# A change to a kernel

A Trainium2 kernel in raw Bass. Each change is traced through the code before it is run; then its result is given, and at the end why.

## The inputs

From the reference program:

~~~python
kernel_name = 'mk_gnn_resnorm_d4_gnn_r32_f2e241'
~~~

The reference program's inputs, by name, type and shape:

~~~text
x: float32 [3125, 128]
src: int32 [100000]
dst: int32 [100000]
L0_gnn_W: float32 [128, 128]
L0_gnn_b: float32 [128]
L0_gnn_a: float32 []
L1_gnn_W1_l: float32 [128, 128]
L1_gnn_b1: float32 [128]
L1_gnn_W1_r: float32 [128, 128]
L1_gnn_W2_l: float32 [128, 128]
L1_gnn_b2: float32 [128]
L1_gnn_W2_r: float32 [128, 128]
L2_gnn_weight: float32 [4, 128, 128]
L2_gnn_w_ih: float32 [384, 128]
L2_gnn_w_hh: float32 [384, 128]
L2_gnn_b_ih: float32 [384]
L2_gnn_b_hh: float32 [384]
L3_gnn_ctx: float32 [1, 64]
L3_gnn_W1: float32 [128, 128]
L3_gnn_b1: float32 [128]
L3_gnn_W2: float32 [128, 128]
L3_gnn_b2: float32 [128]
L3_gnn_Wg: float32 [64, 128]
L3_gnn_bg: float32 [128]
L3_gnn_Wb: float32 [64, 128]
~~~

## The kernel

This version passes the check below. Parts that the changes do not touch are left out, as marked.

~~~python
from contextlib import ExitStack
import concourse.bass as bass
from concourse import mybir
F32 = mybir.dt.float32
F16 = mybir.dt.float16
BF16 = mybir.dt.bfloat16
I32 = mybir.dt.int32
ALU = mybir.AluOpType
ACT = mybir.ActivationFunctionType
AX = mybir.AxisListType
D = 128
P = 125
N = 3125
NC = N // P
E = 100000
EC = E // P
W = 20
WC = NC * W
NWIN = -(-N // W)
LASTW = N - (NWIN - 1) * W
K = 4
RING = 2
ECP = EC + K
WP = (NWIN + 1) // 2
EP, EJ = 100, 8
BIG = 1024.0
HALF = 0.5
ROUND = 12582912.0
# ... lines 29 to 34 stand in the diff
def build(nc, x_d, src_d, dst_d, w0_d, b0_d, a_d, w1l_d, b1_d, w1r_d, w2l_d, b2_d, w2r_d,
          gw_d, wih_d, whh_d, bih_d, bhh_d, ctx_d, w31_d, b31_d, w32_d, b32_d, wg_d, bg_d, wb_d, out_d):
    cm_s = nc.dram_tensor("chunk_bounds", [2, EC], F32, kind="Internal").ap()
    tab_s = nc.dram_tensor("window_table", [WP * 8], I32, kind="Internal").ap()
    wt_s = nc.dram_tensor("weights_turned", [4, D, D], F32, kind="Internal").ap()
    whh_s = nc.dram_tensor("whh_turned", [D, 3 * D], F32, kind="Internal").ap()
    wc_s = nc.dram_tensor("gate_weights", [4, D, 3 * D], F32, kind="Internal").ap()
    rows_s = nc.dram_tensor("gate_rows", [2, D], F32, kind="Internal").ap()
    x2_s = nc.dram_tensor("x2", [N, D], F32, kind="Internal").ap()
# ... lines 44 to 51 stand in the diff
            assert off % 4 == 0 and off + count * size <= ARENA, (off, count)
            words = -(-count * size // 4)
            v = arena[0:parts, off // 4:off // 4 + words]
            return (v if dt == F32 else v.bitcast(dt))[:, 0:count]
        O_XT, O_PA, O_PB, O_AG = 0, 12512, 31712, 44512
# ... lines 57 to 69 stand in the diff
        T = at(O_W + 1536, CPB * D, F32, P).rearrange("p (c f) -> p c f", f=D)
        WCG = at(O_W, 3 * D)
        WHH = at(O_W + 1536, 3 * D)
        O_P3 = O_PA + 12800
        GR = at(O_XS, CPB * P)
        GZ = at(O_U, CPB * P)
        GT = at(O_P3, CPB * P)
        NX = at(O_P3 + 2000, CPB * P)
        Y = at(O_P3 + 4000, CPB * D, F32, P).rearrange("p (c f) -> p c f", f=D)
        ident = at(O_ID, D)
# ... lines 80 to 86 stand in the diff
        mv = small["mv"][0:P].rearrange("p (c t) -> p c t", t=2)
# ... lines 88 to 94 stand in the diff
        LR = at(8832, RING * K * 128, F16, P)
        MR = at(10880, RING * K * WC, F16, P)
        KR = at(26880, RING * K, F16, P)
        WT = at(26896, NWIN, F32, P)
        ZZ = at(27524, 128, F16, P)
# ... lines 100 to 113 left out
        TBI = at(43240, 8, I32, WP)
        WR = at(O_AG, 14 * D)
        TW = at(0, 14 * D)
        WCT = at(10880, 12 * D)
        row = at(51680, 4 * D, F32, 1)
# ... lines 119 to 135 stand in the diff
            return P * b * CPB, P * chunks_of(b)
        plan = {}
        total = {}
        def event(name, key, inc=1):
            total[name] = total.get(name, 0) + inc
            plan[(name,) + key] = total[name]
        for s, (kind, pin, pout) in enumerate(STAGES):
            if kind != "prep":
                event("stage_w", (s,), 16 * {"gcn0": 2, "sage1": 3, "sage2": 3, "gru": 2, "gru_last": 2, "gcn1": 2, "gcn2": 3}[kind])
# ... lines 145 to 151 stand in the diff
                if kind != "prep":
                    own += ["agg_done", "ag_ready", "dense_done"]
                if kind in ("gcn0", "sage1", "sage2", "gcn1", "gcn2"):
                    own += ["dense_free", "u_ready"]
                if kind in ("prep", "gru_last"):
# ... lines 157 to 165 left out
                if kind == "gru_last":
                    own += ["tn_free"]
                if kind in ("gcn0", "sage2", "gru_last", "gcn2"):
                    own += ["var_ready", "sd_ready"]
                if pout is not None:
                    own += ["parts_done"]
# ... lines 172 to 180 stand in the diff
            keys = [(name, t, c) for t in range(s + 1) for c in range(NB) if (t, c) < (s, b)]
            for k in reversed(keys):
# ... lines 183 to 189 stand in the diff
                sp.dma_start(WR[:, k * D:(k + 1) * D], w).then_inc(S["weights_in"], 16)
            sp.dma_start(WR[:, 4 * D:7 * D].rearrange("p (g i) -> p g i", g=3),
                         wih_d.rearrange("(g p) i -> p g i", p=D)).then_inc(S["weights_in"], 16)
            sp.dma_start(WR[:, 7 * D:10 * D].rearrange("p (g i) -> p g i", g=3),
                         whh_d.rearrange("(g p) i -> p g i", p=D)).then_inc(S["weights_in"], 16)
            sp.dma_start(WR[:, 10 * D:14 * D].rearrange("p (l i) -> p l i", l=4),
                         gw_d.rearrange("l p i -> p l i")).then_inc(S["weights_in"], 16)
# ... lines 197 to 202 stand in the diff
            sp.dma_start(gb[:, 0:3], bih_d.rearrange("(g p) -> p g", p=D), allow_slow_non_contiguous=True).then_inc(S["weights_in"], 16)
            sp.dma_start(gb[:, 3:6], bhh_d.rearrange("(g p) -> p g", p=D), allow_slow_non_contiguous=True).then_inc(S["weights_in"], 16)
            sp.dma_start(ab, a_d.rearrange("(a b) -> a b", a=1).to_broadcast([P, 1])).then_inc(S["weights_in"], 16)
            sp.wait_ge(S["turned_kept"], 4)
            sp.dma_start(wt_s.rearrange("k p i -> p k i"),
                         TW[:, 0:4 * D].rearrange("p (k i) -> p k i", k=4)).then_inc(S["wc_kept"], 16)
            sp.dma_start(whh_s, TW[:, 7 * D:10 * D]).then_inc(S["wc_kept"], 16)
            sp.wait_ge(S["wc_done"], 4)
            sp.dma_start(wc_s.rearrange("l p i -> p l i"),
                         WCT.rearrange("p (l i) -> p l i", l=4)).then_inc(S["wc_kept"], 16)
            sp.wait_ge(S["wc_kept"], 48)
            sp.dma_start(ei, src_d.rearrange("(p f) -> p f", p=EP)).then_inc(S["sources_in"], 16)
            sp.wait_ge(S["rows_done"], 1)
            sp.dma_start(rows_s, row[:, 2 * D:4 * D]).then_inc(S["rows_kept"], 16)
            sp.wait_ge(S["dve_step"], step_at["bounds"])
            sp.dma_start(cm_s.rearrange("t (p j) -> p t j", p=EP),
# ... lines 219 to 232 stand in the diff
            for s, (kind, pin, pout) in enumerate(STAGES):
                if kind != "prep":
                    v = before("dense_done", s, 0)
# ... lines 236 to 238 left out
                    if v:
                        sp.wait_ge(S["parts_done"], v)
# ... lines 241 to 253 left out
                if kind == "gcn1":
                    sp.dma_start(WA, w31_d).then_inc(q, 16)
                    sp.dma_start(BB, b31_d.rearrange("(a k) -> a k", a=1).to_broadcast([P, D])).then_inc(q, 16)
                if kind == "gcn2":
                    sp.dma_start(WA, w32_d).then_inc(q, 16)
                    sp.dma_start(WB[0:P], rows_s[0:1, :].to_broadcast([P, D])).then_inc(q, 16)
                    sp.dma_start(BB, rows_s[1:2, :].to_broadcast([P, D])).then_inc(q, 16)
# ... lines 261 to 291 stand in the diff
            pool.wait_ge(S["consts"], 1)
            pool.affine_select(out=ident, in_=ident, compare_op=ALU.not_equal, fill=1.0, base=0,
                               pattern=[[-1, D]], channel_multiplier=1).then_inc(S["consts"], 1)
            pool.iota(WT, [[W * NC, NWIN]], base=0, channel_multiplier=0,
# ... lines 296 to 301 stand in the diff
            pool.memset(KEY[:, EC:ECP], -1.0).then_inc(S["consts"], 1)
            pool.wait_ge(S["rows_mm"], 1)
            pool.memset(LO[:, EC:ECP], -1.0).then_inc(S["consts"], 1)
            pool.wait_ge(S["keys_turned"], 4)
            pool.wait_ge(S["dve_step"], step_at["bounds"])
            pool.iota(CI, [[1, EC]], base=0, channel_multiplier=0,
# ... lines 308 to 314 stand in the diff
            made = {}
            def step(ins, name=None):
                if name is None:
                    n[0] += 1
                    ins.then_inc(S["dve_step"], 1)
                    dve.wait_ge(S["dve_step"], n[0])
                else:
                    made[name] = made.get(name, 0) + 1
                    ins.then_inc(S[name], 1)
                    dve.wait_ge(S[name], made[name])
            dve.wait_ge(S["edges_in"], 16)
# ... lines 326 to 330 left out
            dve.tensor_reduce(CM[:, 0:EJ], dwv, AX.X, ALU.max)
            step(dve.tensor_reduce(CM[:, EJ:2 * EJ], dwv, AX.X, ALU.min))
            step(dve.scalar_tensor_tensor(df, dw, float(WC - W), df, ALU.mult, ALU.add))
            step(dve.tensor_copy(dw, df))
            assert n[0] == step_at["bounds"]
# ... lines 336 to 341 stand in the diff
            step(dve.tensor_scalar(eh, eh, ROUND, None, ALU.add))
            step(dve.tensor_scalar(eh, eh, ROUND, None, ALU.subtract))
            step(dve.scalar_tensor_tensor(es, eh, -float(P), ef, ALU.mult, ALU.add))
            step(dve.scalar_tensor_tensor(dw, eh, float(W), dw, ALU.mult, ALU.add))
            assert n[0] == step_at["keyd"]
            dve.wait_ge(S["gate_done"], 1)
            step(dve.tensor_tensor(row[:, 3 * D:4 * D], row[:, 2 * D:3 * D], row[:, D:2 * D], ALU.mult))
            dve.tensor_tensor(row[:, 3 * D:4 * D], row[:, 3 * D:4 * D], ps[7][0:1, D:2 * D],
                              ALU.add).then_inc(S["rows_done"], 1)
            for g in range(4):
# ... lines 352 to 354 left out
                if g == 2:
                    dve.wait_ge(S["rows_mm"], 1)
                if g == 0:
# ... lines 358 to 364 stand in the diff
            for q in range(2):
                step(dve.tensor_scalar(TMP, CI, -1.0, BIG, ALU.mult, ALU.add))
                step(dve.scalar_tensor_tensor(TMP, CB[:, 0:EC], WID[:, q:q + 1], TMP, ALU.is_ge, ALU.mult))
                step(dve.tensor_reduce(WM[:, q:q + 1], TMP, AX.X, ALU.max))
                step(dve.tensor_scalar(TMP, CI, 1.0, None, ALU.add))
# ... lines 370 to 376 left out
            step(dve.tensor_scalar(WM[:, 4:6], WM[:, 4:6], ROUND, None, ALU.add))
            step(dve.tensor_scalar(WM[:, 4:6], WM[:, 4:6], ROUND, None, ALU.subtract))
            dve.tensor_scalar(WM[:, 4:6], WM[:, 4:6], 1.0, None, ALU.max)
            step(dve.memset(TBI, 0))
# ... lines 381 to 386 stand in the diff
            dve.reg_mov(done, 0)
            regs = [dve.alloc_register("dve_first"), dve.alloc_register("dve_count")]
            with dve.Fori(0, NWIN) as w:
                dve.load(regs, TAB[0:1, bass.ds(w * 4, 2)])
                dve.reg_mov(chunk, regs[0])
                count = dve.snap(regs[1], min_val=1, max_val=EC // K)
                with dve.Fori(0, count) as _i:
                    c = dve.snap(chunk, min_val=0, max_val=EC - 1)
                    t = dve.snap(done, min_val=0, max_val=1 << 20)
                    slot = t & (RING - 1)
                    dve.wait_ge(S["hot_free"], t + 1)
                    rel = KR[:, bass.ds(slot * K, K)]
                    dve.tensor_scalar(rel, KEY[:, bass.ds(c, K)], WT[:, bass.ds(w, 1)], HALF,
                                      ALU.subtract, ALU.mult).then_inc(S["key_rel"], 1)
                    dve.tensor_tensor(LR[:, bass.ds(slot * (K * 128), P * K)].rearrange("p (a b) -> p a b", b=K),
                                      iotax[:, 0:P, :],
                                      LO[:, bass.ds(c, K)].rearrange("p (a b) -> p a b", a=1).broadcast_to([P, P, K]),
                                      ALU.is_equal).then_inc(S["hot_ready"], 1)
                    dve.wait_ge(S["key_rel"], t + 1)
                    dve.tensor_tensor(MR[:, bass.ds(slot * (K * WC), WC * K)].rearrange("p (a b) -> p a b", b=K),
                                      iotax,
                                      rel.rearrange("p (a b) -> p a b", a=1).broadcast_to([P, WC, K]),
                                      ALU.is_equal).then_inc(S["hot_ready"], 1)
                    dve.reg_add(done, done, 1)
                    dve.reg_add(chunk, chunk, K)
            dve.wait_ge(S["deg_mm"], 1)
            deg = ps[7][0:P, 0:NC]
            step(dve.tensor_scalar(s1, deg, 1.0, None, ALU.max))
# ... lines 415 to 421 stand in the diff
            def evac(s, b):
                kind = STAGES[s][0]
                if kind not in ("gcn0", "gcn1", "gcn2"):
                    return
                o_, m = cols(b)
                wait("agg_done", val("agg_done", s, b))
# ... lines 428 to 434 stand in the diff
            def each(m, fn, name=None):
                for j in range(m):
                    ins = fn(j)
                step(ins, name)
            def norm(s, b, v, m, name=None):
                each(m, lambda j: dve.bn_stats(st[:, j, :], v[:, j, :]))
                each(m, lambda j: dve.bn_aggr(mv[:, j, :], st[:, j, :]))
                step(dve.tensor_scalar(rs[:, 0:m], mv[:, 0:m, 1], EPS, None, ALU.add), "var_ready")
                wait("sd_ready", val("sd_ready", s, b))
# ... lines 444 to 478 stand in the diff
                    wait("dense_done", val("dense_done", s, b))
                if kind in ("gcn0", "gcn1"):
                    each(m, lambda j: dve.scalar_tensor_tensor(u[:, j, :], d0[:, j, :], own(dinv, j), BB,
                                                               ALU.mult, ALU.add), "dense_free")
                if kind == "gcn0":
                    step(dve.tensor_scalar(t, u, 0.0, ab[:, 0:1], ALU.min, ALU.mult))
                    step(dve.scalar_tensor_tensor(u, u, 0.0, t, ALU.max, ALU.add))
                    wait("rx_in", val("rx_in", s, b))
                    step(dve.tensor_tensor(u, u, RX[:, 0:m, :], ALU.add), "rx_free")
                    norm(s, b, u, m, "u_ready")
                    split2(u, cs, pout)
                if kind in ("sage1", "sage2"):
                    step(dve.tensor_tensor(u, d1, bb, ALU.add))
                    each(m, lambda j: dve.scalar_tensor_tensor(u[:, j, :], d0[:, j, :], own(s1, j), u[:, j, :],
# ... lines 493 to 513 stand in the diff
                    norm(s, b, u, m, "u_ready")
                if kind.startswith("gru"):
                    o_, q = cols(b)
                    r, z, g_, nx = GR[:, 0:q], GZ[:, 0:q], GT[:, 0:q], NX[:, 0:q]
                    wait("r_ready", val("r_ready", s, b))
                    step(dve.scalar_tensor_tensor(r, ps[5][:, 0:q], gb[:, 5:6], r, ALU.add, ALU.mult))
                    wait("z_ready", val("z_ready", s, b))
                    step(dve.tensor_tensor(r, r, ps[4][:, 0:q], ALU.add), "pre_n")
                    wait("n_ready", val("n_ready", s, b))
                    step(dve.tensor_tensor(g_, XT[:, o_:o_ + q], r, ALU.subtract))
                    step(dve.tensor_tensor(g_, g_, z, ALU.mult))
                    wait("tn_done", before("tn_done", s, b))
                    wait("nx_copied", before("nx_copied", s, b))
                    step(dve.tensor_tensor(nx, r, g_, ALU.add), "nx_ready")
                    wait("tn_done", val("tn_done", s, b))
# ... lines 529 to 531 left out
                    else:
                        wait("rx_in", val("rx_in", s, b))
                        y = Y[:, 0:m, :]
                        step(dve.scalar_tensor_tensor(y, y, 2.0, tn, ALU.mult, ALU.add), "tn_free")
                        norm(s, b, y, m)
                        each(m, lambda j: dve.tensor_scalar(y[:, j, :], y[:, j, :], own(dinv, j), None, ALU.mult), "u_ready")
                        split2(y, cs, pout)
            for s in range(NS):
# ... lines 540 to 544 left out
                for b in range(NB):
                    if b + 1 < NB:
                        evac(s, b + 1)
# ... lines 548 to 554 stand in the diff
                    i = pe.transpose(ps[g][:, (k % 4) * D:(k % 4 + 1) * D], WR[:, k * D:(k + 1) * D], ident)
                i.then_inc(S["weights_turned"], 1)
            pe.matmul(ps[7][0:1, 0:D], ctxc, WGB[:, 0:D], start=True, stop=True)
            pe.matmul(ps[7][0:1, D:2 * D], ctxc, WGB[:, D:2 * D], start=True, stop=True).then_inc(S["rows_mm"], 1)
            pe.wait_ge(S["turned_kept"], 4)
            for l in range(4):
                pe.matmul(ps[l][:, 0:3 * D], TW[:, (10 + l) * D:(11 + l) * D], TW[:, 4 * D:7 * D],
                          start=True, stop=True).then_inc(S["wc_mm"], 1)
            for g in range(4):
                if g == 0:
                    pe.wait_ge(S["dve_step"], step_at["keyd"])
# ... lines 566 to 572 left out
            pe.wait_ge(S["tab_back"], 16)
            pe.wait_ge(S["wc_done"], 4)
            done = pe.alloc_register("pe_steps_done")
            pe.reg_mov(done, 0)
            pe.sem_inc(S["hot_free"], RING)
            regs = [pe.alloc_register("pe_first"), pe.alloc_register("pe_count")]
            def window(w, bank):
# ... lines 580 to 608 stand in the diff
                    pe.wait_ge(S[name], v)
# ... lines 610 to 622 stand in the diff
                                      stop=k == NC - 1 and q == len(pin) - 1)
                i.then_inc(S["agg_done"], 1)
            def dense(s, b):
                kind = STAGES[s][0]
                o_, m = cols(b)
                if b == 0:
                    wait("stage_w", val("stage_w", s))
                wait("ag_ready", val("ag_ready", s, b))
                wait("dense_free", before("dense_free", s, b))
                wait("pre_n", before("pre_n", s, b))
                if kind.startswith("gru"):
                    xt = XT[:, o_:o_ + m]
                    if STAGES[s - 1][0] == "gru":
                        wait("nx_copied", val("nx_copied", s - 1, b))
                    else:
                        wait("xt_ready", val("xt_ready", s - 1, b))
# ... lines 639 to 643 left out
                else:
                    if kind.startswith("sage"):
                        wait("xs_ready", val("xs_ready", s, b))
# ... lines 647 to 651 left out
            def turn(s, b):
                kind = STAGES[s][0]
                if kind.startswith("gru"):
                    wait("nx_ready", val("nx_ready", s, b))
                    prev = (s, b - 1) if b else (s - 1, NB - 1)
                    if STAGES[prev[0]][0] == "gru":
                        wait("parts_done", val("parts_done", *prev))
                    elif b:
                        wait("tn_free", val("tn_free", *prev))
                    for j in range(chunks_of(b)):
                        i = pe.transpose(ps[6][0:P, j * D:(j + 1) * D], NX[:, j * P:(j + 1) * P], ident)
                    i.then_inc(S["tn_done"], 1)
# ... lines 664 to 684 stand in the diff
                act.wait_ge(S["weights_turned"], g + 1)
                m = (4 if g < 3 else 2) * D
                act.activation(TW[:, 4 * g * D:4 * g * D + m], ps[g][:, 0:m], ACT.Copy).then_inc(S["turned_kept"], 1)
            for l in range(4):
                act.wait_ge(S["wc_mm"], l + 1)
                act.activation(WCT[:, 3 * D * l:3 * D * (l + 1)], ps[l][:, 0:3 * D], ACT.Copy).then_inc(S["wc_done"], 1)
            act.wait_ge(S["gate_pre"], 1)
            act.activation(row[:, 2 * D:3 * D], row[:, 2 * D:3 * D], ACT.Sigmoid).then_inc(S["gate_done"], 1)
# ... lines 693 to 706 stand in the diff
            def evac(s, b):
                kind = STAGES[s][0]
                if kind not in ("sage1", "sage2", "gru", "gru_last"):
                    return
                o_, m = cols(b)
                wait("dense_done", before("dense_done", s, b))
                if kind.startswith("sage"):
                    if b == 0:
                        wait("rx_free", total["rx_free"])
                    wait("xt_ready", val("xt_ready", s - 1, b))
# ... lines 717 to 723 stand in the diff
                    o_, m = cols(b)
                    wait("tf_done", val("tf_done", s, b))
                    act.activation(XT[:, o_:o_ + m], ps[7][:, 0:m], ACT.Copy).then_inc(S["xt_ready"], 1)
            def gates(s, b):
                kind = STAGES[s][0]
                o_, q = cols(b)
# ... lines 730 to 736 stand in the diff
                    act.activation(GR[:, 0:q], ps[2][:, 0:q], ACT.Sigmoid, bias=gb[:, 0:1]).then_inc(S["r_ready"], 1)
                    act.activation(GZ[:, 0:q], ps[3][:, 0:q], ACT.Sigmoid, bias=gb[:, 1:2]).then_inc(S["z_ready"], 1)
                    wait("pre_n", val("pre_n", s, b))
                    act.activation(GR[:, 0:q], GR[:, 0:q], ACT.Tanh, bias=gb[:, 2:3]).then_inc(S["n_ready"], 1)
                if kind == "gru":
                    wait("nx_ready", val("nx_ready", s, b))
                    act.activation(XT[:, o_:o_ + q], NX[:, 0:q], ACT.Copy).then_inc(S["nx_copied"], 1)
                if kind in ("gcn0", "sage2", "gru_last", "gcn2"):
                    wait("var_ready", val("var_ready", s, b))
                    act.activation(rs[:, 0:m], rs[:, 0:m], ACT.Sqrt).then_inc(S["sd_ready"], 1)
            for b in range(NB):
                keep_turned(0, b)
            for s in range(1, NS):
                evac(s, 0)
# ... lines 751 to 759 stand in the diff
        'L2_gnn_b_hh', 'L3_gnn_ctx', 'L3_gnn_W1', 'L3_gnn_b1', 'L3_gnn_W2', 'L3_gnn_b2', 'L3_gnn_Wg', 'L3_gnn_bg',
        'L3_gnn_Wb']
_OUT = ((N, D), "float32")
# ... lines 763 to 778 left out
~~~

## The check

Each version is built for the chip and then run in the instruction-level simulator with its race detector on. The run must end, and the outputs must be finite and agree with the reference within bounds. A version can fail by a data race, a semaphore race, a deadlock, NaN or inf, wrong values, a read of memory that it has not written, or a refusal by the build. The simulator fills memory that was never written with NaN and refuses most reads of bytes that still belong to an earlier tile.

## Change 1, to the kernel above

~~~diff
--- before.py
+++ after.py
@@ -29,6 +29,7 @@
 CPB = 4
 NB = -(-NC // CPB)
 SCALE = 4096.0
+ROWB = 11.5
 EPS = 1e-5
 def chunks_of(b):
     return min(CPB, NC - CPB * b)
@@ -44,8 +45,9 @@
     with ExitStack() as ctx:
         def sem(name):
             return ctx.enter_context(nc.semaphore(name))
-        AT = ctx.enter_context(nc.sbuf_tensor("counts", [P, NC, N], F16))
-        ARENA = 55296
+        ATX = ctx.enter_context(nc.sbuf_tensor("counts", [P + 1, NC, N], F16))
+        AT = ATX[0:P]
+        ARENA = 56576
         arena = ctx.enter_context(nc.sbuf_tensor("arena", [128, ARENA // 4], F32))
         def at(off, count, dt=F32, parts=128):
             size = 2 if dt in (F16, BF16) else 4
@@ -57,13 +59,13 @@
         O_XS, O_U, O_W = 46528, 48576, 50624
         O_ID, O_SM = 54208, 54720
         XT = at(O_XT, N)
-        PA = [at(O_PA + 6400 * k, NC * D, BF16, P).rearrange("p (c f) -> p c f", f=D) for k in range(3)]
-        PAh = [at(O_PA + 6400 * k, NC * D, F16, P).rearrange("p (c f) -> p c f", f=D) for k in range(2)]
-        PBh = [at(O_PB + 6400 * k, NC * D, F16, P).rearrange("p (c f) -> p c f", f=D) for k in range(2)]
+        PA = [at(O_PA + 6400 * k, NC * D, F16, P).rearrange("p (c f) -> p c f", f=D) for k in range(2)]
+        PB = [at(O_PB + 6400 * k, NC * D, F16, P).rearrange("p (c f) -> p c f", f=D) for k in range(2)]
         AG = at(O_AG, CPB * P)
         XS = at(O_XS, CPB * P)
         RX = at(O_XS, CPB * D, F32, P).rearrange("p (c f) -> p c f", f=D)
-        U = at(O_U, CPB * D, F32, P).rearrange("p (c f) -> p c f", f=D)
+        U2 = [at(o, CPB * D, F32, P).rearrange("p (c f) -> p c f", f=D) for o in (O_U, O_PA + 12800)]
+        XALL = at(O_PB, NC * D, F32, P).rearrange("p (c f) -> p c f", f=D)
         WA = at(O_W, D)
         WB = at(O_W + 512, D)
         BB = at(O_W + 1024, D, F32, P)
@@ -80,7 +82,7 @@
         o = O_SM
         small = {}
         for name, cnt in (("dinv", NC), ("s1", NC), ("sd", NC), ("mv", 2 * CPB), ("rs", CPB), ("ab", 1),
-                          ("gb", 6), ("st", 6 * CPB)):
+                          ("gb", 6), ("st", 6 * CPB), ("sq", 3), ("mx", 3), ("sc", 3), ("si", 3), ("bd", 3), ("bc", 2)):
             small[name] = at(o, cnt)
             o += cnt * 4
         dinv, s1, sd = (small[k][0:P] for k in ("dinv", "s1", "sd"))
@@ -88,7 +90,12 @@
         st = small["st"][0:P].rearrange("p (c t) -> p c t", t=6)
         rs, ab = small["rs"][0:P], small["ab"][0:P]
         gb = small["gb"]
+        sq, mx, sc, si, bd, bc = (small[k] for k in ("sq", "mx", "sc", "si", "bd", "bc"))
         ones = at(o, 2, F16, P)
+        W31R = at(42496, D)
+        SQT = at(43520, D)
+        XE = at(10880, NC * D, F32, P)
+        DEGR = at(0, N, F16, NC)
         iotax = at(0, WC * K, F16, P).rearrange("p (n k) -> p n k", k=K)
         KEY = at(4000, ECP, F32, P)
         LO = at(7216, ECP, F16, P)
@@ -119,17 +126,17 @@
         ctxc = at(53728, 1, F32, 64)
         WGB = at(7216, 2 * D, F32, 64)
         ps = [ctx.enter_context(nc.psum_tensor(f"bank{i}", [128, 512], F32)) for i in range(8)]
-        names = ("weights_in edges_in sources_in consts weights_turned turned_kept wc_mm wc_done wc_kept rows_mm gate_pre "
+        names = ("x_in x_early sums_ready max_ready deg_in sums_done max_done bounds_root scales_ready weights_in edges_in sources_in consts weights_turned turned_kept wc_mm wc_done wc_kept rows_mm gate_pre "
                  "gate_done rows_done rows_kept dve_step keys_turned keys_kept cm_stored cm_back tab_stored "
-                 "tab_back key_rel hot_ready hot_free win_done win_kept deg_mm deg_plus deg_root stage_w rx_in "
+                 "tab_back pool_step key_rel hot_ready hot_free win_done win_kept deg_mm deg_plus deg_root stage_w rx_in "
                  "rx_free parts_done agg_done ag_ready dense_done dense_free xs_ready xt_ready u_ready tn_done "
-                 "tn_free tf_done sd_ready var_ready r_ready z_ready pre_n n_ready nx_ready nx_copied x2_stored "
-                 "out_stored").split()
+                 "tn_free tf_done sd_ready var_ready r_ready z_ready pre_n n_ready nx_ready nx_copied x2_stored0 "
+                 "x2_stored1 out_stored0 out_stored1").split()
         S = {n: sem(n) for n in names}
         block = ctx.enter_context(nc.Block())
-        STAGES = [("prep", None, PA), ("gcn0", PA, PBh), ("sage1", PBh, PA), ("sage2", PA, PBh),
-                  ("gru", PBh, PAh[0:2]), ("gru", PAh[0:2], PBh), ("gru", PBh, PAh[0:2]),
-                  ("gru_last", PAh[0:2], PBh), ("gcn1", PBh, PA), ("gcn2", PA, None)]
+        STAGES = [("prep", None, PA), ("gcn0", PA, PB), ("sage1", PB, PA), ("sage2", PA, PB),
+                  ("gru", PB, PA), ("gru", PA, PB), ("gru", PB, PA),
+                  ("gru_last", PA, PB), ("gcn1", PB, PA), ("gcn2", PA, None)]
         NS = len(STAGES)
         gru_no = {4: 0, 5: 1, 6: 2, 7: 3}
         def cols(b):
@@ -145,7 +152,7 @@
             for b in range(NB):
                 k = (s, b)
                 own = []
-                if kind in ("prep", "gcn0", "gru_last"):
+                if kind in ("gcn0", "gru_last"):
                     event("rx_in", k, 16)
                 if kind == "gcn0":
                     own += ["rx_free"]
@@ -172,9 +179,9 @@
                 for n in own:
                     event(n, k)
                 if kind == "sage2":
-                    event("x2_stored", k, 16)
+                    event(f"x2_stored{b % 2}", k, 16)
                 if kind == "gcn2":
-                    event("out_stored", k, 16)
+                    event(f"out_stored{b % 2}", k, 16)
         def val(name, s, b=None):
             return plan[(name, s) if b is None else (name, s, b)]
         def before(name, s, b):
@@ -183,7 +190,7 @@
                 if k in plan:
                     return plan[k]
             return None
-        step_at = {"bounds": 7, "keyd": 13, "table": 35}
+        step_at = {"bounds": 7, "keyd": 15, "table": 37}
         @block.sync
         def _(sp):
             for k, w in enumerate((w1l_d, w1r_d, w2l_d, w2r_d)):
@@ -197,6 +204,9 @@
             sp.dma_start(WGB[:, 0:D], wg_d).then_inc(S["weights_in"], 16)
             sp.dma_start(WGB[:, D:2 * D], wb_d).then_inc(S["weights_in"], 16)
             sp.dma_start(ctxc, ctx_d.rearrange("a k -> k a")).then_inc(S["weights_in"], 16)
+            sp.dma_start(W31R, w31_d).then_inc(S["weights_in"], 16)
+            sp.dma_start(bc[:, 0:1], b1_d.rearrange("(p a) -> p a", a=1)).then_inc(S["weights_in"], 16)
+            sp.dma_start(bc[:, 1:2], b31_d.rearrange("(p a) -> p a", a=1)).then_inc(S["weights_in"], 16)
             sp.dma_start(row[:, 0:D], bg_d.rearrange("(a k) -> a k", a=1)).then_inc(S["weights_in"], 16)
             sp.dma_start(row[:, D:2 * D], b32_d.rearrange("(a k) -> a k", a=1)).then_inc(S["weights_in"], 16)
             sp.dma_start(di, dst_d.rearrange("(p f) -> p f", p=EP)).then_inc(S["edges_in"], 16)
@@ -219,14 +229,17 @@
                          CM.rearrange("p (t j) -> p t j", t=2)).then_inc(S["cm_stored"], 16)
             sp.wait_ge(S["cm_stored"], 16)
             sp.wait_ge(S["keys_kept"], 4)
+            sp.dma_start(XE.rearrange("p (c f) -> p c f", f=D), x_d.rearrange("(c p) f -> p c f", p=P)).then_inc(S["x_early"], 16)
             for t in range(2):
                 sp.dma_start(CB[:, t * EC:(t + 1) * EC], cm_s[t:t + 1, :].to_broadcast([WP, EC])).then_inc(S["cm_back"], 16)
             sp.wait_ge(S["dve_step"], step_at["table"])
             sp.dma_start(tab_s.rearrange("(p k) -> p k", p=WP), TBI).then_inc(S["tab_stored"], 16)
             sp.wait_ge(S["tab_stored"], 16)
             sp.dma_start(TAB, tab_s.rearrange("(a k) -> a k", a=1)).then_inc(S["tab_back"], 16)
-            sp.wait_ge(S["wc_kept"], 48)
+            sp.dma_start(XALL, x_d.rearrange("(c p) f -> p c f", p=P)).then_inc(S["x_in"], 16)
             sp.wait_ge(S["rows_kept"], 16)
+            sp.wait_ge(S["win_kept"], 2 + NWIN)
+            sp.dma_start(DEGR, ATX[P:P + 1].rearrange("p c d -> p (c d)")).then_inc(S["deg_in"], 16)
             xv = x_d.rearrange("(c p) f -> p c f", p=P)
             x2v = x2_s.rearrange("(c p) f -> p c f", p=P)
             ov = out_d.rearrange("(c p) f -> p c f", p=P)
@@ -261,31 +274,26 @@
                 for b in range(NB):
                     n = chunks_of(b)
                     cs = slice(CPB * b, CPB * b + n)
-                    if kind in ("prep", "gcn0", "gru_last"):
-                        if kind == "prep" and b == 0:
-                            sp.wait_ge(S["deg_mm"], 1)
-                        if kind == "prep" and b:
-                            sp.wait_ge(S["u_ready"], val("u_ready", s, b - 1))
-                        if kind == "gcn0":
-                            if b:
-                                sp.wait_ge(S["rx_free"], val("rx_free", s, b - 1))
-                            else:
-                                sp.wait_ge(S["u_ready"], before("u_ready", s, 0))
+                    if kind in ("gcn0", "gru_last"):
+                        if kind == "gcn0" and b:
+                            sp.wait_ge(S["rx_free"], val("rx_free", s, b - 1))
                         if kind == "gru_last" and b:
                             sp.wait_ge(S["parts_done"], val("parts_done", s, b - 1))
                             sp.wait_ge(S["tf_done"], val("tf_done", s, b - 1))
                         if kind == "gru_last" and b == 0:
-                            sp.wait_ge(S["x2_stored"], total["x2_stored"])
+                            for i in ("x2_stored0", "x2_stored1"):
+                                sp.wait_ge(S[i], total[i])
                         to = Y if kind == "gru_last" else RX
                         frm = x2v if kind == "gru_last" else xv
                         sp.dma_start(to[:, 0:n, :], frm[:, cs, :]).then_inc(S["rx_in"], 16)
                     if kind == "sage2":
                         sp.wait_ge(S["u_ready"], val("u_ready", s, b))
-                        sp.dma_start(x2v[:, cs, :], U[:, 0:n, :]).then_inc(S["x2_stored"], 16)
+                        sp.dma_start(x2v[:, cs, :], U2[b % 2][:, 0:n, :]).then_inc(S[f"x2_stored{b % 2}"], 16)
                     if kind == "gcn2":
                         sp.wait_ge(S["u_ready"], val("u_ready", s, b))
-                        sp.dma_start(ov[:, cs, :], U[:, 0:n, :]).then_inc(S["out_stored"], 16)
-            sp.wait_ge(S["out_stored"], total["out_stored"])
+                        sp.dma_start(ov[:, cs, :], U2[b % 2][:, 0:n, :]).then_inc(S[f"out_stored{b % 2}"], 16)
+            for i in ("out_stored0", "out_stored1"):
+                sp.wait_ge(S[i], total[i])
         @block.gpsimd
         def _(pool):
             pool.memset(ident, 0.0).then_inc(S["consts"], 1)
@@ -296,6 +304,9 @@
                       allow_small_or_imprecise_dtypes=True).then_inc(S["consts"], 1)
             pool.memset(ZZ, 0.0).then_inc(S["consts"], 1)
             pool.memset(ones, 1.0).then_inc(S["consts"], 1)
+            lrv = LR.rearrange("p (r k b) -> p r k b", r=RING, b=K)
+            pool.memset(lrv[:, :, P:P + 1, :], 1.0).then_inc(S["consts"], 1)
+            pool.memset(lrv[:, :, P + 1:128, :], 0.0).then_inc(S["consts"], 1)
             pool.wait_ge(S["wc_kept"], 48)
             pool.iota(iotax, [[1, WC], [0, K]], base=0, channel_multiplier=0,
                       allow_small_or_imprecise_dtypes=True).then_inc(S["consts"], 1)
@@ -308,7 +319,11 @@
                       allow_small_or_imprecise_dtypes=True).then_inc(S["consts"], 1)
             pool.iota(WID, [[1, 2]], base=0, channel_multiplier=2,
                       allow_small_or_imprecise_dtypes=True).then_inc(S["consts"], 1)
-        CONST_EARLY, CONST_IOTAX, CONST_ALL = 5, 8, 10
+            pool.wait_ge(S["sums_ready"], 1)
+            pool.partition_all_reduce(sq, sq, 128, bass.bass_isa.ReduceOp.add).then_inc(S["sums_done"], 1)
+            pool.wait_ge(S["max_ready"], 1)
+            pool.partition_all_reduce(mx, mx, 128, bass.bass_isa.ReduceOp.max).then_inc(S["max_done"], 1)
+        CONST_EARLY, CONST_IOTAX, CONST_ALL = 7, 8, 12
         @block.vector
         def _(dve):
             n = [0]
@@ -336,6 +351,12 @@
             dve.wait_ge(S["rows_mm"], 1)
             dve.tensor_tensor(row[:, 2 * D:3 * D], ps[7][0:1, 0:D], row[:, 0:D], ALU.add).then_inc(S["gate_pre"], 1)
             dve.tensor_tensor(gb[:, 0:2], gb[:, 0:2], gb[:, 3:5], ALU.add)
+            dve.wait_ge(S["weights_in"], 16 * 18)
+            for j, w in enumerate((WR[:, 0:D], WR[:, D:2 * D], W31R)):
+                step(dve.tensor_tensor_reduce(SQT, w, w, 1.0, 0.0, ALU.mult, ALU.add, sq[:, j:j + 1]),
+                     None if j < 2 else "sums_ready")
+            dve.scalar_tensor_tensor(mx[:, 0:2], bc, -1.0, bc, ALU.mult, ALU.max)
+            dve.memset(mx[:, 2:3], 0.0)
             dve.wait_ge(S["sources_in"], 16)
             step(dve.tensor_copy(ef, ei))
             step(dve.tensor_scalar(eh, ef, 1.0 / P, -0.5 + 0.5 / P, ALU.mult, ALU.add))
@@ -358,7 +379,7 @@
                     dve.wait_ge(S["wc_kept"], 48)
                 dve.tensor_scalar(to, ps[6][0:P, 0:4 * EP].rearrange("p (j c) -> p j c", j=4),
                                   1.0 if g < 2 else HALF, None, ALU.mult).then_inc(S["keys_kept"], 1)
-            dve.wait_ge(S["consts"], 6)
+            dve.wait_ge(S["consts"], CONST_IOTAX)
             step(dve.tensor_scalar(iotax, iotax, HALF, None, ALU.mult))
             dve.wait_ge(S["cm_back"], 32)
             dve.wait_ge(S["consts"], CONST_ALL)
@@ -381,6 +402,10 @@
             dve.tensor_copy(tb[:, :, 0:1], WM[:, 0:2].rearrange("p (q k) -> p q k", k=1))
             step(dve.tensor_copy(tb[:, :, 1:2], WM[:, 4:6].rearrange("p (q k) -> p q k", k=1)))
             assert n[0] == step_at["table"], n[0]
+            dve.wait_ge(S["x_early"], 16)
+            dve.tensor_reduce(mx[0:P, 2:3], XE, AX.X, ALU.max)
+            step(dve.tensor_reduce(bd[0:P, 0:1], XE, AX.X, ALU.min))
+            step(dve.scalar_tensor_tensor(mx[0:P, 2:3], bd[0:P, 0:1], -1.0, mx[0:P, 2:3], ALU.mult, ALU.max), "max_ready")
             dve.wait_ge(S["tab_back"], 16)
             done = dve.alloc_register("dve_steps_done")
             chunk = dve.alloc_register("dve_chunk")
@@ -415,7 +440,23 @@
             dve.reciprocal(s1, s1)
             dve.tensor_scalar(sd, deg, 1.0, None, ALU.add).then_inc(S["deg_plus"], 1)
             dve.wait_ge(S["deg_root"], 1)
-            step(dve.reciprocal(dinv, sd))
+            dve.reciprocal(dinv, sd)
+            dve.wait_ge(S["max_done"], 1)
+            dve.wait_ge(S["bounds_root"], 1)
+            dve.tensor_copy(bd[:, 0:1], mx[:, 2:3])
+            step(dve.tensor_tensor(bd[:, 1:2], sq[:, 0:1], sq[:, 1:2], ALU.add))
+            step(dve.scalar_tensor_tensor(bd[:, 1:2], bd[:, 1:2], ROWB, mx[:, 0:1], ALU.mult, ALU.add))
+            step(dve.scalar_tensor_tensor(bd[:, 2:3], sq[:, 2:3], ROWB, mx[:, 1:2], ALU.mult, ALU.add))
+            step(dve.tensor_scalar(bd, bd, 2.0 ** -60, 2.0 ** 100, ALU.max, ALU.min))
+            bi, sci, sii = bd.bitcast(I32), sc.bitcast(I32), si.bitcast(I32)
+            step(dve.tensor_scalar(bi, bi, 23, None, ALU.logical_shift_right))
+            step(dve.tensor_copy(sc, bi))
+            dve.tensor_scalar(si, sc, -14.0, None, ALU.add)
+            step(dve.tensor_scalar(sc, sc, -1.0, 268.0, ALU.mult, ALU.add))
+            step(dve.tensor_copy(bi, sc))
+            step(dve.tensor_scalar(sci, bi, 23, None, ALU.logical_shift_left))
+            step(dve.tensor_copy(bi, si))
+            step(dve.tensor_scalar(sii, bi, 23, None, ALU.logical_shift_left), "scales_ready")
             def wait(name, v):
                 if v:
                     dve.wait_ge(S[name], v)
@@ -428,7 +469,7 @@
                 wait("dense_done", before("dense_done", s, b))
                 wait("xt_ready", val("xt_ready", s - 1, b))
                 agg = ps[val("agg_done", s, b) % 2][:, 0:m]
-                scale = 1.0 / SCALE if kind == "gcn1" else 1.0
+                scale = {"gcn0": si[:, 0:1], "gcn1": 1.0 / SCALE, "gcn2": si[:, 2:3]}[kind]
                 made["ag_ready"] = made.get("ag_ready", 0) + 1
                 dve.scalar_tensor_tensor(AG[:, 0:m], agg, scale, XT[:, o_:o_ + m], ALU.mult,
                                          ALU.add).then_inc(S["ag_ready"], 1)
@@ -444,35 +485,31 @@
                 step(dve.reciprocal(rs[:, 0:m], rs[:, 0:m]))
                 each(m, lambda j: dve.tensor_scalar(v[:, j, :], v[:, j, :], mv[:, j, 0:1], rs[:, j:j + 1],
                                                     ALU.subtract, ALU.mult), name)
-            def split2(v, cs, out):
-                step(dve.tensor_scalar(out[0][:, cs, :], v, SCALE, None, ALU.mult))
-                step(dve.scalar_tensor_tensor(out[1][:, cs, :], v, SCALE, out[0][:, cs, :], ALU.mult,
+            def split2(v, cs, out, scale=SCALE):
+                step(dve.tensor_scalar(out[0][:, cs, :], v, scale, None, ALU.mult))
+                step(dve.scalar_tensor_tensor(out[1][:, cs, :], v, scale, out[0][:, cs, :], ALU.mult,
                                               ALU.subtract), "parts_done")
-            def split3(u, t, cs, out):
-                step(dve.tensor_copy(out[0][:, cs, :], u))
-                step(dve.tensor_tensor(t, u, out[0][:, cs, :], ALU.subtract))
-                step(dve.tensor_copy(out[1][:, cs, :], t))
-                step(dve.tensor_tensor(out[2][:, cs, :], t, out[1][:, cs, :], ALU.subtract), "parts_done")
             def elem(s, b):
                 kind, pin, pout = STAGES[s]
                 m = chunks_of(b)
                 c0 = CPB * b
                 cs = slice(c0, c0 + m)
-                u, t = U[:, 0:m, :], T[:, 0:m, :]
+                u, t = U2[b % 2][:, 0:m, :], T[:, 0:m, :]
                 d0 = ps[2][0:P, 0:m * D].rearrange("p (c f) -> p c f", f=D)
                 d1 = ps[3][0:P, 0:m * D].rearrange("p (c f) -> p c f", f=D)
                 bb = BB.rearrange("p (a f) -> p a f", a=1).broadcast_to([P, m, D])
                 def own(v, j):
                     return v[:, c0 + j:c0 + j + 1]
                 if not kind.startswith("gru"):
-                    wait("tf_done", before("tf_done", s, b))
-                    if b:
-                        wait("x2_stored", plan.get(("x2_stored", s, b - 1)))
-                        wait("out_stored", plan.get(("out_stored", s, b - 1)))
+                    if b >= 2:
+                        wait("tf_done", plan.get(("tf_done", s, b - 2)))
+                        for i in (f"x2_stored{b % 2}", f"out_stored{b % 2}"):
+                            wait(i, plan.get((i, s, b - 2)))
+                    else:
+                        wait("tf_done", before("tf_done", s, 0))
                 if kind == "prep":
-                    wait("rx_in", val("rx_in", s, b))
-                    each(m, lambda j: dve.tensor_scalar(u[:, j, :], RX[:, j, :], own(dinv, j), None, ALU.mult), "u_ready")
-                    split3(u, t, cs, pout)
+                    each(m, lambda j: dve.tensor_scalar(u[:, j, :], XALL[:, c0 + j, :], own(dinv, j), None, ALU.mult), "u_ready")
+                    split2(u, cs, pout, sc[0:P, 0:1])
                     return
                 wait("stage_w", val("stage_w", s))
                 if not kind.startswith("gru"):
@@ -493,21 +530,21 @@
                                                                ALU.mult, ALU.add), "dense_free")
                 if kind == "sage1":
                     step(dve.tensor_scalar(u, u, 0.0, None, ALU.max), "u_ready")
-                    split3(u, t, cs, pout)
+                    split2(u, cs, pout, sc[0:P, 1:2])
                 if kind == "sage2":
-                    step(dve.tensor_tensor(t, PBh[0][:, cs, :], PBh[1][:, cs, :], ALU.add))
+                    step(dve.tensor_tensor(t, PB[0][:, cs, :], PB[1][:, cs, :], ALU.add))
                     step(dve.scalar_tensor_tensor(u, t, 1.0 / SCALE, u, ALU.mult, ALU.add))
                     norm(s, b, u, m, "u_ready")
                     split2(u, cs, pout)
                 if kind == "gcn1":
                     step(dve.scalar_tensor_tensor(u, u, 0.2, u, ALU.mult, ALU.max))
                     each(m, lambda j: dve.tensor_scalar(u[:, j, :], u[:, j, :], own(dinv, j), None, ALU.mult), "u_ready")
-                    split3(u, t, cs, pout)
+                    split2(u, cs, pout, sc[0:P, 2:3])
                 if kind == "gcn2":
                     each(m, lambda j: dve.scalar_tensor_tensor(u[:, j, :], d0[:, j, :], own(dinv, j), WB[0:P],
                                                                ALU.mult, ALU.mult), "dense_free")
                     step(dve.tensor_tensor(u, u, bb, ALU.add))
-                    step(dve.tensor_tensor(t, PBh[0][:, cs, :], PBh[1][:, cs, :], ALU.add))
+                    step(dve.tensor_tensor(t, PB[0][:, cs, :], PB[1][:, cs, :], ALU.add))
                     step(dve.tensor_scalar(t, t, 1.0 / SCALE, None, ALU.mult))
                     each(m, lambda j: dve.scalar_tensor_tensor(u[:, j, :], t[:, j, :], own(sd, j), u[:, j, :],
                                                                ALU.mult, ALU.add))
@@ -548,7 +585,7 @@
                     elem(s, b)
         @block.tensor
         def _(pe):
-            pe.wait_ge(S["weights_in"], 16 * 15)
+            pe.wait_ge(S["weights_in"], 16 * 18)
             pe.wait_ge(S["consts"], CONST_EARLY)
             for g in range(4):
                 for k in range(4 * g, min(4 * g + 4, 14)):
@@ -580,29 +617,27 @@
                 pe.load(regs, TAB[0:1, bass.ds(w * 4, 2)])
                 count = pe.snap(regs[1], min_val=1, max_val=EC // K)
                 pe.wait_ge(S["win_kept"], w + 1)
-                pe.matmul(ps[bank][0:P, 0:2], ZZ[:, 0:P], ZZ[:, 0:2], start=True, stop=False, skip_group_check=True)
+                pe.matmul(ps[bank][:, 0:2], ZZ, ZZ[:, 0:2], start=True, stop=False, skip_group_check=True)
                 with pe.Fori(0, count) as _i:
                     t = pe.snap(done, min_val=0, max_val=1 << 20)
                     slot = t & (RING - 1)
                     pe.wait_ge(S["hot_ready"], 2 * t + 2)
-                    lo = LR[:, bass.ds(slot * (K * 128), P * K)].rearrange("p (a b) -> p a b", b=K)
+                    lo = LR[:, bass.ds(slot * (K * 128), 128 * K)].rearrange("p (a b) -> p a b", b=K)
                     mo = MR[:, bass.ds(slot * (K * WC), WC * K)].rearrange("p (a b) -> p a b", b=K)
                     for k in range(K):
-                        i = pe.matmul(ps[bank][0:P, 0:WC], lo[:, :, k], mo[:, :, k], start=False, stop=False,
+                        i = pe.matmul(ps[bank][:, 0:WC], lo[:, :, k], mo[:, :, k], start=False, stop=False,
                                       skip_group_check=True)
                     i.then_inc(S["hot_free"], 1)
                     pe.reg_add(done, done, 1)
-                pe.matmul(ps[bank][0:P, 0:2], ZZ[:, 0:P], ZZ[:, 0:2], start=False, stop=True,
+                pe.matmul(ps[bank][:, 0:2], ZZ, ZZ[:, 0:2], start=False, stop=True,
                           skip_group_check=True).then_inc(S["win_done"], 1)
             with pe.Fori(0, (NWIN - 1) // 2) as pair:
                 window(pair * 2, 0)
                 window(pair * 2 + 1, 1)
             window(NWIN - 1, 0)
-            pe.wait_ge(S["win_kept"], 2 + NWIN)
+            pe.wait_ge(S["deg_in"], 16)
             for c in range(NC):
-                for k in range(NC):
-                    i = pe.matmul(ps[7][0:P, c:c + 1], AT[:, k, c * P:(c + 1) * P], ones[:, 0:1],
-                                  start=k == 0, stop=k == NC - 1)
+                i = pe.matmul(ps[7][0:P, c:c + 1], DEGR[:, c * P:(c + 1) * P], ones[0:NC, 0:1], start=True, stop=True)
             i.then_inc(S["deg_mm"], 1)
             def wait(name, v):
                 if v:
@@ -610,13 +645,14 @@
             def spmm(s, b):
                 pin = STAGES[s][1]
                 o_, m = cols(b)
-                prev = before("agg_done", s, b)
                 g = val("agg_done", s, b)
                 if g > 2:
                     wait("ag_ready", g - 2)
                 agg = ps[g % 2][:, 0:m]
                 for k in range(NC):
                     if b == 0 and k % CPB == 0:
+                        if k // CPB >= NB - 2 or s == 1:
+                            turn(s - 1, k // CPB)
                         wait("parts_done", val("parts_done", s - 1, k // CPB))
                     for q, part in enumerate(pin):
                         i = pe.matmul(agg, part[:, k, :], AT[:, k, o_:o_ + m], start=k == 0 and q == 0,
@@ -664,21 +700,18 @@
                 if ("u_ready", s, b) in plan and kind != "gcn2":
                     wait("u_ready", val("u_ready", s, b))
                     wait("xt_ready", before("xt_ready", s, b))
-                    v = Y if kind == "gru_last" else U
+                    v = Y if kind == "gru_last" else U2[b % 2]
                     for j in range(chunks_of(b)):
                         i = pe.transpose(ps[7][:, j * P:(j + 1) * P], v[:, j, :], ident[0:P, 0:P])
                     i.then_inc(S["tf_done"], 1)
-            for b in range(NB):
-                turn(0, b)
             for s in range(1, NS):
                 spmm(s, 0)
                 for b in range(NB):
                     if b + 1 < NB:
                         spmm(s, b + 1)
                     dense(s, b)
-                    if b:
+                    if 0 < b < NB - 1:
                         turn(s, b - 1)
-                turn(s, NB - 1)
         @block.scalar
         def _(act):
             for g in range(4):
@@ -693,14 +726,16 @@
             act.sem_inc(S["win_kept"], 2)
             def keep(w, bank, m):
                 act.wait_ge(S["win_done"], w + 1)
-                v = ps[bank][0:P, 0:WC].rearrange("p (c d) -> p c d", d=W)[:, :, 0:m]
-                act.activation(AT[:, :, bass.ds(w * W, m)], v, ACT.Copy).then_inc(S["win_kept"], 1)
+                v = ps[bank][0:P + 1, 0:WC].rearrange("p (c d) -> p c d", d=W)[:, :, 0:m]
+                act.activation(ATX[:, :, bass.ds(w * W, m)], v, ACT.Copy).then_inc(S["win_kept"], 1)
             with act.Fori(0, (NWIN - 1) // 2) as pair:
                 keep(pair * 2, 0, W)
                 keep(pair * 2 + 1, 1, W)
             keep(NWIN - 1, 0, LASTW)
             act.wait_ge(S["deg_plus"], 1)
             act.activation(sd, sd, ACT.Sqrt).then_inc(S["deg_root"], 1)
+            act.wait_ge(S["sums_done"], 1)
+            act.activation(sq, sq, ACT.Sqrt).then_inc(S["bounds_root"], 1)
             def wait(name, v):
                 if v:
                     act.wait_ge(S[name], v)
@@ -717,7 +752,8 @@
                     act.activation(XS[:, 0:m], XT[:, o_:o_ + m], ACT.Copy).then_inc(S["xs_ready"], 1)
                 wait("agg_done", val("agg_done", s, b))
                 agg = ps[val("agg_done", s, b) % 2][:, 0:m]
-                scale = 1.0 if kind == "sage2" else 1.0 / SCALE
+                scale = si[:, 1:2] if kind == "sage2" else 1.0 / SCALE
+                wait("scales_ready", 1)
                 act.activation(AG[:, 0:m], agg, ACT.Copy, scale=scale).then_inc(S["ag_ready"], 1)
             def keep_turned(s, b):
                 if ("xt_ready", s, b) in plan:
@@ -730,7 +766,8 @@
                 m = chunks_of(b)
                 if kind.startswith("gru"):
                     wait("dense_done", val("dense_done", s, b))
-                    wait("x2_stored", total["x2_stored"])
+                    wait("x2_stored0", total["x2_stored0"])
+                    wait("x2_stored1", total["x2_stored1"])
                     wait("tf_done", before("tf_done", 4, 0))
                     wait("parts_done", before("parts_done", 4, 0))
                     wait("nx_ready", before("nx_ready", s, b))
@@ -751,9 +788,10 @@
                 for b in range(NB):
                     if b + 1 < NB:
                         evac(s, b + 1)
-                    if b:
+                    if 0 < b < NB - 1:
                         keep_turned(s, b - 1)
                     gates(s, b)
+                keep_turned(s, NB - 2)
                 keep_turned(s, NB - 1)
 _INS = ['x', 'src', 'dst', 'L0_gnn_W', 'L0_gnn_b', 'L0_gnn_a', 'L1_gnn_W1_l', 'L1_gnn_b1', 'L1_gnn_W1_r',
         'L1_gnn_W2_l', 'L1_gnn_b2', 'L1_gnn_W2_r', 'L2_gnn_weight', 'L2_gnn_w_ih', 'L2_gnn_w_hh', 'L2_gnn_b_ih',
~~~

### Trace

1. The hunks, in order.
- ROWB = 11.5 is added.
- `counts` grows to 126 partitions (ATX, with AT = ATX[0:P]) and ARENA to 56576.
- PA and PB become two F16 parts each. U becomes U2, two slots at O_U and O_PA+12800. XALL is added at O_PB.
- Small buffers sq, mx, sc, si, bd, bc are added, with W31R, SQT, XE and DEGR.
- New semaphores include x_in, x_early, sums/max_ready and _done, deg_in, bounds_root, scales_ready. x2_stored and out_stored are split by parity.
- Prep loses its rx_in event. step_at becomes 15 and 37.
- Sync gains loads of W31R, bc, XE, XALL, DEGR and loses the prep RX loads.
- Pool gains two LR memsets and two all-reduces. The const thresholds become 7, 8, 12.
- Vector gains the norms, the maxima and the scale building. split3 becomes split2 with a scale; prep reads XALL.
- Tensor uses 128-row windows, takes degrees from DEGR, and makes late turns inside `spmm`.
- Scalar keeps P+1 rows, adds a Sqrt, uses a pointer scale, and moves keep_turned.

2. Space. ATX takes 25*3125*2 = 156250 bytes. With 56576 that is 212826, against about 208 KiB. It fits, and padding to 32 gives 212832. The small list has 118+17 = 135 words, 540 bytes, so `o` ends at 55260 and `ones` ends at 55264, inside the arena.

3. Constants. Pool order is ident 1, affine 2, WT 3, ZZ 4, ones 5, LR memsets 6 and 7, iotax 8, KEY 9, LO 10, CI 11, WID 12. This matches 7, 8, 12. weights_in goes from 15 to 18 loads, and both waits use 16*18. The norm loop puts two increments on dve_step and the third on sums_ready, so 13 becomes 15 and 35 becomes 37.

4. Window columns. `lrv[:, :, P:P + 1, :]` sets column 125 to one and 126..127 to zero. The Vector engine writes only P*K elements per slot, so these persist. Output row 125 of each window is the column sum of MR. A padded key of -1 gives rel -0.5 in window 0 and matches no iotax value, so it adds nothing. `ps[bank][:, 0:2]` with 128-column ZZ opens all four quadrants. ATX row 125 therefore holds edges per source chunk and destination.

5. Degrees. DEGR [25, 3125] takes bytes 0..6250, over iotax and KEY. Does a Vector read still run there? `sp.wait_ge(S["win_kept"], 2 + NWIN)` follows win_done, which follows the last hot_ready, so those reads are over. The Tensor queue waits `deg_in` 16, which inherits win_kept. The matmul contracts 25 partitions and gives [125, 1]. The DMA's source is [1, 78125] and its destination [25, 3125]: equal element counts, different shapes. The Trainium skill does not say whether the builder refuses that; it stays a small risk.

6. Scales. With e the biased exponent of the bound, sc has exponent field 268-e and si e-14, so sc*si = 1. The bound times sc lies below 2^15, within F16. Clamping keeps e in 67..227, and both fields stay legal. A normalised row has norm about 11.31, under 11.5. gcn1's output is multiplied by dinv again, so its row sum stays at most 1. sq[:, 0:2] come from w1l and w1r, the right pair. The `step` calls separate each dependent read. The Scalar queue waits scales_ready before using si[:, 1:2].

7. U2 slots. U2[1] covers 25312..27360, over GT and 48 bytes of NX. GRU writes of GT follow n_ready, and `gates` waits both x2_stored totals first. In elem, block b >= 2 waits tf_done and the parity stores of b-2; blocks 0 and 1 wait the last tf_done of the previous stage. The reuse is ordered.

8. Late turns, deadlock question, at gru_last b = 6. Sync waits tf_done(7,5). The Tensor queue reaches turn(7,5) at k = 20 of spmm(8,0), after parts_done(7,0..4), needing u_ready(7,5) and xt_ready(7,4), both available. Then k = 24 runs turn(7,6): nx_ready(7,6) comes from elem(7,6) after gates(7,6), tn_done releases the Vector engine, and var_ready releases the Sqrt. keep_turned(7,5) then gives xt_ready(7,5), which turn(7,6) awaits before its second transpose. No cycle forms. Banks 6 and 7 are apart from the open accumulation in 0 or 1.

9. XE. `dve.wait_ge(S["x_early"], 16)` stands directly before `dve.tensor_reduce(mx[0:P, 2:3], XE, ...)`. XE occupies 10880..23680 and is read before the window loop overwrites MR. Other buffers at lines 100 to 113 are left out, so overlaps with them are undecided.

10. XALL. Its writer is `sp.dma_start(XALL, x_d.rearrange(...)).then_inc(S["x_in"], 16)`. Its reader is the prep line `dve.tensor_scalar(u[:, j, :], XALL[:, c0 + j, :], own(dinv, j), ...)`. The removed line before that reader was `wait("rx_in", val("rx_in", s, b))`. Which wait replaces it? The name x_in is new, so every use must appear as an added line. It occurs only in `names` and in the DMA's increment; no engine waits on it.

11. Could another chain order the pair? Before prep the Vector engine waits x_early, tab_back, hot_free, deg_mm, deg_root, max_done and bounds_root. deg_mm leads through the Tensor queue to deg_in, and from there to Sync having issued DEGR after XALL. Issue order does not give completion: the Trainium skill's DMA page states that DMAs through the same engine or queue are not ordered, and that the full count on the completion semaphore is the ordering available. The full count of deg_in belongs to DEGR; tab_back belongs to TAB. In prep, b = 0 or 1 waits only an absent tf_done, and b = 2..6 wait tf_done(0, b-2), which starts from those same reads. All seven blocks, chunks 0..24, read XALL without a wait on its load's own semaphore.

12. On the timeline the load is issued before 157 windows, so the bytes have very likely landed and the values would be right. That does not give an order: likely the write remains concurrent with the reads for the race detector. The later split2 of gcn0 writing PB over XALL lacks the same wait.

13. Weighing. The missing x_in wait holds on every schedule and is met at prep block 0. The DMA shape question is only possible and undecided. The forecast is a data race between the XALL load and the Vector engine's prep read.

Verdict before the run: it fails with a data race (chance of passing: 4 in 100).

### Result

The version failed with a semaphore race.

~~~text
SemaphoreRace: The program ends on core 0 but no engine of the core is ordered after these semaphore increments. Wait for each on core 0 before the program ends (a plain Pool drain also waits for Pool's own DMAs):
  semaphore $100 x_in: SP (I-91) (incremented it to 16)
~~~

## Trying a fix

Step 10 found this fault: `x_in`, semaphore $100, raised to 16 by SP (I-91), the `XALL` load, has no waiter. The Vector engine must wait for 16 before prep reads `XALL`; that orders both the reads and the program's end. The other new semaphores have printed waiters.

~~~diff
--- before.py
+++ after.py
@@ -509,4 +509,5 @@
                         wait("tf_done", before("tf_done", s, 0))
                 if kind == "prep":
+                    wait("x_in", 16)
                     each(m, lambda j: dve.tensor_scalar(u[:, j, :], XALL[:, c0 + j, :], own(dinv, j), None, ALU.mult), "u_ready")
                     split2(u, cs, pout, sc[0:P, 0:1])
~~~

One load raises `x_in` to exactly 16, so the repeated wait in all seven prep blocks is met once it lands. It orders the reads, the later `PB` writes and the end after the load. No deadlock arises, since Sync issues the load before waiting on the windows. A hidden fault remains possible: left-out buffers, such as `TAB`, may overlap `XALL` or `XE`. The printed buffers there are retired first, so passing is likely. Chance of passing: 86 in 100.

The patched version passed the check.

The pass confirms that the wait clears the report and that no second fault showed; the patched version was not run on a chip. It cures the fault. One wait before the stage loop would do too. "The other new semaphores have printed waiters" is false: `pool_step` has neither a printed waiter nor a printed increment. The forecast's `TAB` overlap was a guess at left-out lines.

## Why change 1 failed

The message states the deciding rule: before the program ends, some engine of the core must be ordered after each DMA's semaphore increment. Before the change, prep's `wait("rx_in", val("rx_in", s, b))` ordered both the data and the semaphore; the change removed it and gave the new load none.

The Trainium skill's DMA page says that a later DMA on the same queue can complete before an earlier one has finished writing, and that the ordering available is the full count on the earlier DMA's own completion semaphore. The tab_back wait guarantees nothing about XALL.

The trace in hindsight. The forecast of steps 12 and 13 named the wrong kind of failure. Step 10 had already written "no engine waits on it", which is the reported fault. Step 12 then went on with "the write remains concurrent with the reads for the race detector", assuming that a data race would be the report. It never asked what a checker does with an increment that nobody waits for. Following `x_in` to the closing loop over `("out_stored0", "out_stored1")` would have shown it left unobserved at the end on every schedule, so a semaphore race deserved a place in the forecast. Why the XALL read was not reported is not shown.

Step 5's open question about the DEGR shapes, [1, 78125] against [25, 3125], is settled for this build and check: the patched version keeps them and passes. The other counts (212826 bytes, 135 words, thresholds 7, 8, 12, and 15 and 37 for `step_at`) hold on recount.

To carry over. When a change replaces a load and its semaphore, search for a wait on the new name. If there is none, and nothing else orders an engine after the load's increment, expect this checker to report a data race at the consumer's read if that is unordered, and otherwise the unobserved increment as a semaphore race.
